# A change to a kernel

A Trainium2 kernel in raw Bass. Each change is traced through the code before it is run; then its result is given, and at the end why.

## The inputs

The reference program's inputs, by name, type and shape:

~~~text
x: float32 [3125, 256]
src: int32 [50000]
dst: int32 [50000]
edge_type_8: int32 [50000]
L0_gnn_W: float32 [8, 256, 256]
L0_gnn_W_root: float32 [256, 256]
L0_gnn_bias: float32 [256]
L0_ffn_Wr: float32 [256, 8]
L0_ffn_br: float32 [8]
L0_ffn_ln_g: float32 [8, 256]
L0_ffn_ln_b: float32 [8, 256]
L0_ffn_W1: float32 [8, 256, 1024]
L0_ffn_b1: float32 [8, 1024]
L0_ffn_W2: float32 [8, 1024, 256]
L0_ffn_b2: float32 [8, 256]
~~~

## The kernel

This version passes the check below. Parts that the changes do not touch are left out, as marked.

~~~python
from contextlib import ExitStack
import concourse.bass as bass
from concourse import mybir
P = 128
F32, F16 = mybir.dt.float32, mybir.dt.float16
I32, U32 = mybir.dt.int32, mybir.dt.uint32
ALU = mybir.AluOpType
ACT = mybir.ActivationFunctionType
AX = mybir.AxisListType
ENG = mybir.EngineType
ds = bass.ds
W_SCALE = 64.0
# ... lines 13 to 16 left out
def wait_from_first(eng, sem, value):
    if not (isinstance(value, int) and value <= 0):
        eng.wait_ge(sem, value)
def build(nc, a, out):
# ... lines 21 to 23 left out
    NX = a["L0_ffn_Wr"].shape[1]
# ... lines 25 to 27 left out
    ET = ceil_div(E, P)
    EC = ceil_div(ET, P)
    KC = D // P
    HC = H // P
    UNROLL = 8
    PAIRS = ET + NT - 1
    PW = ceil_div(PAIRS, UNROLL) * UNROLL
# ... lines 35 to 42 left out
    with ExitStack() as whole:
        def sem(name):
            return whole.enter_context(nc.semaphore(name))
        def sb(name, shape, dt, ctx=whole):
            return ctx.enter_context(nc.sbuf_tensor(name, shape, dt))
# ... lines 48 to 53 left out
        iota_row = sb("iota_row", [P, P], F32)
# ... lines 55 to 63 left out
        def link(dve, ins):
            done_steps[0] += 1
            ins.then_inc(steps, 1)
            dve.wait_ge(steps, done_steps[0])
# ... lines 68 to 73 left out
        dst_rel = sb("dst_rel", [P, PW], F32)
        weight = sb("weight", [P, PW], F32)
# ... lines 76 to 79 left out
        with ExitStack() as s2:
# ... lines 81 to 84 left out
            assert N <= 4096 and PAIRS < 2048
# ... lines 86 to 92 left out
            wgh = sb("wgh", [P, KC, RD], F16, s2)
            wgl = sb("wgl", [P, KC, RD], F16, s2)
            bias_row = sb("bias_row", [P, D], F32, s2)
            raw = sb("raw", [2 * KC * NX + HC * NX, P], F32, s2)
            xt = sb("xt", [P, 2, 2, KC * P], F16, s2)
# ... lines 98 to 107 left out
            dst_h, src_h, typ_h, off_h, tile_h = (sb(n, [P, EC, P], F16, s2) for n in ("dst_h", "src_h", "typ_h", "off_h", "tile_h"))
            ident_h = sb("ident_h", [P, P], F16, s2)
            cnt_f = sb("cnt_f", [P, EC, P], F32, s2)
            cnt_hi, cnt_lo = sb("cnt_hi", [P, EC, P], F16, s2), sb("cnt_lo", [P, EC, P], F16, s2)
            pair_hot = sb("pair_hot", [P, EC, PW], F16, s2)
            before_end = sb("before_end", [P, EC, PW], F16, s2)
# ... lines 114 to 168 left out
            with nc.Block() as block:
# ... lines 170 to 229 left out
                def _(pool):
# ... lines 231 to 233 left out
                    pool.affine_select(out=ident[:], in_=ones[:], compare_op=ALU.is_equal, fill=0.0,
                                       base=0, pattern=[[-1, P]], channel_multiplier=1).then_inc(consts_ready, 1)
                    pool.affine_select(out=ident_h[:], in_=ones[:], compare_op=ALU.is_equal, fill=0.0,
# ... lines 237 to 244 left out
                    pool.iota(iota_row[:], [[1, P]], base=0, channel_multiplier=0, **imp).then_inc(consts_ready, 1)
# ... lines 246 to 329 left out
                def _(act):
                    def normalize(t):
                        g, k = group_of(t)
                        act.wait_ge(shift_ready, g + 1)
                        nc.scalar.activation(xs[:, t, :], xs[:, t, :], ACT.Identity, bias=shift[g][:, k:k + 1],
                                             scale=rstd[g][:, k:k + 1]).then_inc(xn_made, 1)
# ... lines 336 to 338 left out
                    def weight_hi(q):
                        act.wait_ge(wg_loaded[q], 32 if q < NY else 16)
                        nc.scalar.activation(wgh[:, :, piece(q)], wg32[:, :, piece(q)], ACT.Copy, scale=W_SCALE).then_inc(wg_hi, 1)
                    def turned_hi(t):
                        act.wait_ge(turned, t + 1)
                        wait_from_first(act, root_made, t - 1)
                        nc.scalar.activation(xt[:, t % 2, 0, :], p_turn[t % 2][:, 0:D], ACT.Copy).then_inc(xt_hi, 1)
                    def evict(t, q):
                        act.wait_ge(y_made, NY * t + (q + 1))
                        nc.scalar.activation(ystage[:, t % 2, 2 * q:2 * q + 2, :],
                                             p_y[q][:, :].rearrange("p (r d) -> p r d", d=D),
                                             ACT.Copy, scale=1.0 / W_SCALE).then_inc(y_left, 1)
# ... lines 351 to 361 left out
                    for q in range(NY + 1):
                        weight_hi(q)
# ... lines 364 to 378 left out
                def _(dve):
# ... lines 380 to 396 left out
                    def weight_lo(q):
                        dve.wait_ge(wg_hi, q + 1)
                        V.scalar_tensor_tensor(wgl[:, :, piece(q)], wg32[:, :, piece(q)], W_SCALE, wgh[:, :, piece(q)],
# ... lines 400 to 404 left out
                    def evict(t, q):
                        dve.wait_ge(y_made, NY * t + (q + 1))
                        V.tensor_scalar(ystage[:, t % 2, 2 * q:2 * q + 2, :],
                                        p_y[q][:, :].rearrange("p (r d) -> p r d", d=D), 1.0 / W_SCALE,
                                        None, ALU.mult).then_inc(y_right, 1)
                    def keep_root(t):
                        dve.wait_ge(root_made, t + 1)
                        V.scalar_tensor_tensor(acc[:, t, :], p_root[:, 0:D], 1.0 / W_SCALE, bias_row[:],
                                               ALU.mult, ALU.add).then_inc(root_kept, 1)
                    def find_spans():
# ... lines 415 to 419 left out
                        V.tensor_scalar(is_last[:], tile_no[:], float(ET - 1), FAR, ALU.is_equal, ALU.mult)
# ... lines 421 to 456 left out
                    def keep_dst():
                        dve.wait_ge(dst_made, 1)
                        link(dve, V.tensor_scalar(rel_from[:], blk_f[:], -float(P), MID, ALU.mult, ALU.add))
                        V.tensor_tensor(dst_rel[:], rel_from[:], p_edge[:, 0:PW], ALU.add).then_inc(dst_kept, 1)
# ... lines 461 to 466 left out
                    def run_marks():
# ... lines 468 to 472 left out
                        V.tensor_tensor(same[:, 1:ET], run_dst[:, 1:ET], run_dst[:, 0:ET - 1], ALU.is_equal)
                        V.tensor_scalar(at_first[:], run_dst[:], run_dst[:, 0:1], None, ALU.is_equal)
                        V.tensor_scalar(at_last[:], run_dst[:], run_dst[:, ET - 1:ET], None, ALU.is_equal)
# ... lines 476 to 478 left out
                    def type_hots():
                        link(dve, V.tensor_tensor(type_hot[:], run_typ[:].unsqueeze(1).to_broadcast([P, R, ET]),
                                                  iota_rel[:].unsqueeze(2).to_broadcast([P, R, ET]), ALU.is_equal))
# ... lines 482 to 494 left out
                    def carry_masks():
                        dve.wait_ge(ends_made, 1)
                        V.scalar_tensor_tensor(from_left[:], p_edge[:, 0:P], run_dst[:, ET - 1:ET], lower[:], ALU.is_equal, ALU.mult)
                        link(dve, V.scalar_tensor_tensor(from_right[:], p_edge[:, P:2 * P], run_dst[:, 0:1], upper[:],
                                                         ALU.is_equal, ALU.mult))
# ... lines 500 to 518 left out
                    def weights():
                        dve.wait_ge(cnt_made, 1)
                        link(dve, V.tensor_scalar(cnt_one[:], p_edge[:, 0:PW], 1.0, None, ALU.max))
                        V.reciprocal(weight[:], cnt_one[:])
                    def keep_params():
                        dve.wait_ge(par_turned, 1)
                        V.tensor_copy(params[:], p_edge[:, 0:params.shape[1]]).then_inc(par_kept, 1)
                    V.memset(acc[:, NT, :], 0.0)
                    statistics(0)
                    shifts(0)
                    turned_lo(0)
                    for q in range(NY + 1):
                        weight_lo(q)
                    dve.wait_ge(bias_loaded, 16)
                    dve.wait_ge(consts_ready, 9)
                    for t in range(NT):
                        if t + 1 < NT:
                            turned_lo(t + 1)
                        wait_from_first(dve, y_stored[t % 2], 32 * (t // 2))
                        evict(t, 2)
                        evict(t, 3)
                        keep_root(t)
                        if t == 0:
                            statistics(1)
                            shifts(1)
                        if t == 1:
                            find_spans()
                        if t == 2:
                            statistics(2)
                        if t == 3:
                            shifts(2)
                            keep_rows()
                            run_marks()
                        if t == 4:
                            type_hots()
                        if t == 5:
                            find_begins()
                        if t == 6:
                            pair_hots()
                        if t == 7:
                            carry_masks()
                            statistics(3)
                        if t == 8:
                            shifts(3)
                            count_ahead(range(0, 2))
                        if t == 9:
                            keep_blocks()
                            count_ahead(range(2, 4))
                        if t == 10:
                            count_ahead(range(4, 7))
                        if t == 11:
                            keep_dst()
                            count_ahead(range(7, R))
                            count_behind(range(0, 1))
                        if t == 12:
                            count_behind(range(1, 4))
                        if t == 13:
                            keep_tiles()
                            count_behind(range(4, 6))
                        if t == 14:
                            count_behind(range(6, R))
                            ends_counts()
                        if t == 16:
                            keep_carried()
                            add_carried(ahead, 0, at_first)
                        if t == 17:
                            add_carried(behind, 1, at_last)
                        if t == 18:
                            link(dve, V.tensor_tensor(ahead[:], ahead[:], behind[:], ALU.add))
                        if t == 19:
                            keep_params()
                            link(dve, V.tensor_tensor(ahead[:], ahead[:], type_hot[:], ALU.mult))
                        if t == 20:
                            own_counts()
                        if t == 22:
                            split_counts()
                        if t == 23:
                            weights()
        w1h = sb("w1h", [P, KC * NX, H], F16)
        w1l = sb("w1l", [P, KC * NX, H], F16)
        w2 = sb("w2", [P, 2 * NX, HC // 2, 2, D], F16)
        TG = 5
        NG = NT // TG
        assert NT == TG * NG and NG % 2 == 1 and NG >= 3
        def row_group(t, n, ap):
            return ap[ds(t * P, n * P), :].rearrange("(t p) d -> p t d", p=P)
# ... lines 605 to 611 stand in the diff
            PIECES = 4 * KC * NX
# ... lines 613 to 618 stand in the diff
            p_sum = [ps(f"p_sum{k}", s3) for k in range(SUMS)]
            rows_in = [sem(f"edge_rows_in{u}") for u in range(UNITS)]
            hots_weighed, summed, added = sem("hots_weighed"), sem("summed"), sem("added")
            w_loaded = [sem("w_piece0_loaded"), sem("w_piece1_loaded")]
            w_hi, w_lo = sem("w_hi"), sem("w_lo")
            gather_clear, tiles_in = sem("gather_clear"), sem("tiles_in")
            w1_src = a["L0_ffn_W1"].rearrange("e (c k) h -> (e c) k h", k=P)
            w2_src = a["L0_ffn_W2"].rearrange("e (f q k) d -> (e f) k q d", f=2, k=P)
            assert LO_FROM + LO_EVERY * PIECES < PAIRS
            def w_part(n, part):
                i, half = n // 2 % (KC * NX), n % 2
                if n < PIECES // 2:
                    return (w1h, w1l)[part][:, i, half * HALF_H:(half + 1) * HALF_H]
                return w2[:, i, half * HC // 4:(half + 1) * HC // 4, part, :]
            def staged(n):
                return wstage[n % 2] if n < PIECES // 2 else wstage[n % 2].rearrange("p (q d) -> p q d", d=D)
            with nc.Block() as block:
                @block.sync
                def _(sp):
                    for t in range(0, ET, UNIT):
                        n = min(UNIT, ET - t)
                        sp.wait_ge(rows_in[t // UNIT % UNITS], 16 * (UNIT * (t // RING) + n))
                        sp.sem_inc(tiles_in, n)
                @block.gpsimd
                def _(pool):
                    for t in range(ET):
                        if t % UNIT == 0 and t + UNIT > RING:
                            pool.wait_ge(summed, t + UNIT - RING + NT - 1)
                            pool.sem_inc(gather_clear)
                        pool.indirect_dma_start(
                            out=gathered[:, (t + 1) % RING, :], out_offset=None, in_=y_table[:, :],
                            in_offset=bass.IndirectOffsetOnAxis(ap=row_idx[:, t:t + 1], axis=0),
                        ).then_inc(rows_in[t // UNIT % UNITS], 16)
                @block.scalar
                def _(act):
                    def load(n):
                        i, half = n // 2 % (KC * NX), n % 2
                        wait_from_first(act, w_lo, n - 1)
                        if n < PIECES // 2:
                            source = w1_src[i, :, half * HALF_H:(half + 1) * HALF_H]
# ... lines 659 to 673 stand in the diff
                        return nc.values_load_multi_w_load_instructions(
                            tile_need[0:1, p:p + UNROLL], engines=(ENG.PE,), min_val=0, max_val=ET,
                            skip_runtime_bounds_check_because="a tile's number and one")[1]
                    tiles_needed = pe.alloc_register("tiles_needed")
                    for p in range(PAIRS):
                        if p % UNROLL == 0:
                            need = tiles_of(p)
                        pe.wait_ge(hots_weighed, p + 1)
                        pe.reg_alu(tiles_needed, need[p % UNROLL], 1, ALU.max)
                        pe.wait_ge(tiles_in, tiles_needed)
                        wait_from_first(pe, added, p - SUMS + 1)
                        pe.matmul(p_sum[p % SUMS][:, 0:D], hot_w[:, p % HOTS, :],
                                  gathered[:, ds(need[p % UNROLL] % RING, 1), :].rearrange("p a d -> p (a d)"),
                                  start=True, stop=True).then_inc(summed, 1)
# ... lines 688 to 697 stand in the diff
                            skip_runtime_bounds_check_because="clamped to DUMMY on chip")[1]
                    def add(p, no):
                        dve.wait_ge(summed, p + 1)
                        wait_from_first(dve, added, p)
                        here = acc[:, ds(no, 1), :].rearrange("p a d -> p (a d)")
                        V.tensor_tensor(here, p_sum[p % SUMS][:, 0:D], here, ALU.add).then_inc(added, 1)
                    def weight_lo(n):
# ... lines 705 to 718 stand in the diff
        logits = sb("logits", [P, NT, NX], F32)
        slot_read = sb("slot_read", [P, ST], F32)
        slot_add = sb("slot_add", [P, ST], F32)
        tile_expert = sb("tile_expert", [P, ST], I32)
        b2_loaded = sem("b2_loaded")
        with ExitStack() as s4:
            def arr(name, shape, dt=F32):
                return sb(name, [P] + list(shape), dt, s4)
            x_in = arr("x_in", [2, TG, D])
            xn = arr("xn", [2, TG, D])
            xn_t = arr("xn_t", [4, D])
            stats, mv = arr("stats4", [TG, 6]), arr("mv4", [2, TG, 2])
            var_eps, std, rstd = (arr(n, [2, 2, TG]) for n in ("var_eps4", "std4", "rstd4"))
            shift, stretch = arr("shift", [2, TG]), arr("stretch", [NT])
            iota_e, iota_slot, trash = arr("iota_e", [NX]), arr("iota_slot", [ST]), arr("trash", [1])
            later_h, ones_h = arr("later_h", [P], F16), arr("ones_h", [P], F16)
            not_first = arr("not_first", [NX, NT])
            valid, far, tok_c = (arr(n, [NT]) for n in ("valid", "far", "tok_c"))
            hot_k = x_first_f[:, 0:2 * NT * NX].rearrange("p (k t e) -> p k t e", k=2, e=NX)
            top = [arr(f"top{k}", [NT]) for k in range(2)]
            rest, both, gate = (x_first_f[:, (2 + n) * NT * NX:(3 + n) * NT * NX].rearrange("p (t e) -> p t e", e=NX) for n in range(3))
            assert 5 * NT * NX <= TG * D
            which, gap, ratio, one_more = (arr(n, [NT]) for n in ("which", "gap", "ratio", "one_more"))
            wk = arr("wk", [2, NT])
            chosen = arr("chosen", [NX, NT], F16)
            rounded, tiles_f, end_e, begin_e = (arr(n, [NX]) for n in ("rounded", "tiles_f", "end_e", "begin_e"))
            where = arr("where", [2, NT])
            scaled, slot_no, slot_tile, slot_row = (arr(n, [2, NT]) for n in ("scaled", "slot_no", "slot_tile", "slot_row"))
            expert_f, expert_c = arr("expert_f", [ST]), arr("expert_c", [ST])
            x_in_f = x_in[:].rearrange("p b t d -> p (b t d)")
            HALF_N = float(N // 2)
            assert N // 2 + P < 2048
            ended = x_in_f[:, 0:ST * NX].rearrange("p (s e) -> p s e", e=NX)
            FREE, LN = ST * NX, NT * NX
            lower_than, cand = (x_in_f[:, FREE + n * LN:FREE + (n + 1) * LN].rearrange("p (t e) -> p t e", e=NX) for n in (0, 1))
            scan, place, place2 = (x_in_f[:, FREE + n * LN:FREE + (n + 1) * LN].rearrange("p (e t) -> p e t", e=NX) for n in (2, 3, 4))
            place_k = x_in_f[:, FREE + 5 * LN:FREE + 7 * LN].rearrange("p (k t e) -> p k t e", k=2, e=NX)
            row_hot, slot_hot = arr("row_hot", [2, TG, P], F16), arr("slot_hot", [2, TG, 2, ST], F16)
            used, token = arr("used", [ST]), arr("token", [ST])
            unused = arr("unused", [ST])
            p_turn = [ps(f"p_turn4{k}", s4) for k in range(2)]
            p_logit = [ps(f"p_logit{k}", s4) for k in range(2)]
            p_later, p_tot, p_slot = ps("p_later", s4), ps("p_tot", s4), ps("p_slot", s4)
            x1_ready, x1_stored = sem("x1_ready"), sem("x1_stored")
            xn_ready, xn_stored = sem("xn_ready"), [sem("xn_stored0"), sem("xn_stored1")]
            var_ready, root_ready, shift_ready = sem("var_ready4"), sem("root_ready4"), sem("shift_ready")
            turned, kept, tile_logit = sem("turned4"), sem("kept4"), sem("tile_logit")
            iotas_ready, gap_ready, ratio_ready = sem("iotas_ready"), sem("gap_ready"), sem("ratio_ready")
            gate_ready, gate_stored = sem("gate_ready"), sem("gate_stored")
            chosen_ready, ranks_ready = sem("chosen_ready"), sem("ranks_ready")
            tile_hots, row_hots, token_hots, hots_used = sem("tile_hots"), sem("row_hots"), sem("token_hots"), sem("hots_used")
            EARLY_T = (NG - 1) * TG
            with nc.Block() as block:
                @block.sync
                def _(sp):
                    def load(g):
                        par = g % 2
                        if g == NG - 1:
                            sp.dma_start(x_in[:, par, 0:TG - 1, :], row_group(g * TG, TG - 1, x)).then_inc(x_in_loaded[par], 16)
                            sp.dma_start(x_in[0:LAST, par, TG - 1, :], x[(NT - 1) * P:N, :]).then_inc(x_in_loaded[par], 16)
                        else:
                            sp.dma_start(x_in[:, par, :, :], row_group(g * TG, TG, x)).then_inc(x_in_loaded[par], 16)
                    load(1)
                    load(2)
                    for g in range(NG + 1):
                        if g < NG:
                            sp.wait_ge(x1_ready, g + 1)
                            if g > 0 and g + 2 < NG:
                                load(g + 2)
                            sp.dma_start(row_group(g * TG, TG, out), acc[:, g * TG:(g + 1) * TG, :]).then_inc(x1_stored, 16)
                        if g > 0:
                            sp.wait_ge(xn_ready, TG * g)
                            sp.dma_start(row_group((g - 1) * TG, TG, xn_table)[:, :, 0:D], xn[:, (g - 1) % 2, :, :]
                                         ).then_inc(xn_stored[(g - 1) % 2], 16)
                    sp.dma_start(out[NT * P:N + P, :], acc[0:N + P - NT * P, NT, :]).then_inc(x1_stored, 16)
                    sp.wait_ge(gate_ready, 1)
                    sp.dma_start(row_group(0, NT, xn_table)[:, :, D:D + NX], gate).then_inc(gate_stored, 16)
                    sp.wait_ge(x1_stored, 16 * (NG + 1))
                    sp.wait_ge(xn_stored[0], 16 * ((NG + 1) // 2))
                    sp.wait_ge(xn_stored[1], 16 * (NG // 2))
# ... lines 799 to 809 left out
                def _(act):
                    def normalize(g, t):
                        nc.scalar.activation(xn[:, g % 2, t, :], acc[:, g * TG + t, :], ACT.Identity,
                                             bias=shift[:, g % 2, t:t + 1], scale=rstd[:, g % 2, 1, t:t + 1]).then_inc(xn_ready, 1)
                    def keep(g, t):
# ... lines 815 to 817 left out
                        nc.scalar.activation(xn_t[:, n % 4, :], p_turn[n % 2][:, 0:D], ACT.Copy).then_inc(kept, 1)
# ... lines 819 to 834 left out
                    for u in range(2 * NG):
                        act.wait_ge(tile_hots, u + 1)
                        wait_from_first(act, hots_used, u - 1)
                        for t in range(TG):
                            no = u // 2 * TG + t
                            ins = nc.scalar.activation(slot_hot[:, u % 2, t, 1, :], slot_hot[:, u % 2, t, 0, :], ACT.Copy,
                                                       scale=tok_c[:, no:no + 1])
                        ins.then_inc(token_hots, 1)
                @block.tensor
                def _(pe):
# ... lines 845 to 853 left out
                    for n in range(NT):
# ... lines 855 to 857 left out
                        bank, at = divmod(n, EARLY_T)
# ... lines 859 to 876 left out
                def _(dve):
                    V = nc.vector
                    BIG = 12582912.0
                    def residual(g):
                        nodes = acc[:, g * TG:(g + 1) * TG, :]
                        if g == 0:
                            dve.wait_ge(x_first_loaded, 16)
                        else:
                            dve.wait_ge(x_in_loaded[g % 2], 16 * ((g - 1) // 2) + (32 if g == NG - 1 else 16))
                        nodes_x = x_in[:, g % 2, :, :] if g > 0 else x_first[:]
# ... lines 887 to 918 left out
                    def choose(first, end):
# ... lines 920 to 924 left out
                        for k, source in enumerate((logits, rest)):
# ... lines 926 to 929 left out
                            link(dve, V.tensor_tensor(hot_k[:, k, at, :], experts, per_tile(which[:, at]), ALU.is_equal))
# ... lines 931 to 974 left out
                    for u in range(2 * NG):
                        k, tiles = u % 2, slice(u // 2 * TG, (u // 2 + 1) * TG)
                        wait_from_first(dve, hots_used, u - 1)
                        V.tensor_tensor(slot_hot[:, k, :, 0, :], iota_slot[:].unsqueeze(1).to_broadcast([P, TG, ST]),
                                        slot_tile[:, k, tiles].unsqueeze(2).to_broadcast([P, TG, ST]),
                                        ALU.is_equal).then_inc(tile_hots, 1)
                        V.tensor_tensor(row_hot[:, k, :, :], iota_row[:].unsqueeze(1).to_broadcast([P, TG, P]),
                                        slot_row[:, k, tiles].unsqueeze(2).to_broadcast([P, TG, P]), ALU.is_equal
# ... lines 983 to 1001 left out
                    link(dve, V.tensor_scalar(unused[:], used[:], 0.0, trash[:, 0:1], ALU.is_equal, ALU.mult))
                    V.scalar_tensor_tensor(slot_add[:], token[:], -1.0, unused[:], ALU.add, ALU.add)
        with ExitStack() as s5:
# ... lines 1005 to 1011 left out
            xe_h = sb("xe_h", [P, 2, KC, P], F16, s5)
            xe_l = sb("xe_l", [P, 2, KC, P], F16, s5)
            h32 = sb("h32", [P, 2, HALF * P], F32, s5)
            h_h = sb("h_h", [P, 2, H], F16, s5)
            h_l = sb("h_l", [P, 2, H], F16, s5)
# ... lines 1017 to 1043 left out
            with nc.Block() as block:
# ... lines 1045 to 1080 left out
                def _(act):
                    def set_read(s, half, par):
                        if exists(s):
                            wait_from_first(act, rows_in[par], 16 * half)
                            nc.scalar.activation(read_now[:, par:par + 1], slot_read[:, ds(s, 1)], ACT.Copy).then_inc(read_set, 1)
                    def set_add(s, half, par):
                        if exists(s):
                            wait_from_first(act, y_added[par], 16 * half)
                            nc.scalar.activation(add_now[:, par:par + 1], slot_add[:, ds(s, 1)], ACT.Copy).then_inc(add_set, 1)
                    def x_hi(s, par):
                        if exists(s):
                            act.wait_ge(xe_made, KC * s + KC)
                            nc.scalar.activation(xe_h[:, par, :, :], xe[:], ACT.Copy).then_inc(xe_hi, 1)
                    def tick(s, half, par, expert):
                        set_read(s + 2, half + 1, par)
                        set_add(s - 2, half - 1, par)
                        for k in range(2):
                            act.wait_ge(hidden_made, 2 * s + (k + 1))
                            wait_from_first(act, h_ready, 2 * s - (1 - k))
                            for q in range(HALF):
                                ins = nc.scalar.activation(
                                    h32[:, k, q * P:(q + 1) * P], p_h[k][:, q * P:(q + 1) * P], ACT.Gelu,
                                    bias=params[:, ds(expert * HC + (B10 + k * HALF + q), 1)], scale=1.0 / W_SCALE)
# ... lines 1104 to 1108 left out
                            nc.scalar.activation(h_h[:, par, k * HALF * P:(k + 1) * HALF * P], h32[:, k, :], ACT.Copy).then_inc(h_hi, 1)
# ... lines 1110 to 1119 left out
                def _(pe):
# ... lines 1121 to 1126 left out
                    def up(s, par, expert, hc):
                        k, q = divmod(hc, HALF)
# ... lines 1129 to 1168 left out
                def _(dve):
# ... lines 1170 to 1182 left out
                    def weigh(s, half, par, expert):
                        if exists(s):
                            dve.wait_ge(y_made, s + 1)
                            if s == 0:
                                dve.wait_ge(b2_loaded, 16)
                            wait_from_first(dve, y_ready, s)
                            V.scalar_tensor_tensor(y_lo[:], p_y[par][:, D:2 * D], 1.0 / W_SCALE,
                                                   b2_rows[:, ds(expert, 1), :].rearrange("p a d -> p (a d)"),
                                                   ALU.mult, ALU.add).then_inc(y_lo_made, 1)
                            dve.wait_ge(y_lo_made, s + 1)
                            V.scalar_tensor_tensor(y0[:], p_y[par][:, 0:D], 1.0 / W_SCALE, y_lo[:],
                                                   ALU.mult, ALU.add).then_inc(y_part, 1)
                            dve.wait_ge(y_part, s + 1)
                            wait_from_first(dve, y_added[par], 16 * half)
                            V.tensor_scalar(y[:, par, :], y0[:], gate_now[:, s % 4:s % 4 + 1], None, ALU.mult).then_inc(y_ready, 1)
# ... lines 1198 to 1201 left out
                    def tick(s, half, par, before, expert, after):
# ... lines 1203 to 1205 left out
                        weigh(s - 1, half - 1 + par, 1 - par, before)
# ... lines 1207 to 1215 left out
                    weigh(ST - 1, (ST - 1) // 2, (ST - 1) % 2, last[0])
# ... lines 1217 to 1231 left out
~~~

## The check

Each version is built for the chip and then run in the instruction-level simulator with its race detector on. The run must end, and the outputs must be finite and agree with the reference within bounds. A version can fail by a data race, a semaphore race, a deadlock, NaN or inf, wrong values, a read of memory that it has not written, or a refusal by the build. The simulator fills memory that was never written with NaN and refuses most reads of bytes that still belong to an earlier tile.

## Change 1, to the kernel above

~~~diff
--- before.py
+++ after.py
@@ -605,7 +605,7 @@
         x_first = sb("x_first", [P, TG, D], F32)
         x_in_loaded, x_first_loaded = [sem("x_in_loaded0"), sem("x_in_loaded1")], sem("x_first_loaded")
         with ExitStack() as s3:
-            UNIT, HOTS, SUMS = 2, 8, 4
+            UNIT, HOTS, ONES, SUMS = 2, 6, 4, 4
             UNITS = RING // UNIT
             AHEAD = 6
             HALF_H = H // 2
@@ -613,6 +613,10 @@
             LO_FROM, LO_EVERY = 6, 5
             gathered = sb("gathered", [P, RING, D], F32, s3)
             hot_w = sb("hot_w", [P, HOTS, P], F32, s3)
+            hot_one = sb("hot_one", [P, ONES, P], F16, s3)
+            iota_h = sb("iota_h", [P, P], F16, s3)
+            LOAD_AFTER = 2
+            hots_made = sem("hots_made")
             x_first_f = x_first[:].rearrange("p t d -> p (t d)")
             wstage = [x_first_f[:, k * HALF_H:(k + 1) * HALF_H] for k in range(2)]
             assert 2 * HALF_H <= TG * D
@@ -659,15 +663,26 @@
                         else:
                             source = w2_src[i, :, half * HC // 4:(half + 1) * HC // 4, :]
                         act.dma_start(staged(n), source).then_inc(w_loaded[n % 2], 16)
+                    def weigh(p):
+                        act.wait_ge(hots_made, p + 1)
+                        wait_from_first(act, summed, p - HOTS + 1)
+                        nc.scalar.activation(hot_w[:, p % HOTS, :], hot_one[:, p % ONES, :], ACT.Copy,
+                                             scale=weight[:, p:p + 1]).then_inc(hots_weighed, 1)
+                    def weight_hi(n):
+                        act.wait_ge(w_loaded[n % 2], 16 * (n // 2) + 16)
+                        nc.scalar.activation(w_part(n, 0), staged(n), ACT.Copy, scale=W_SCALE).then_inc(w_hi, 1)
                     load(0)
                     load(1)
-                    for n in range(PIECES):
-                        act.wait_ge(w_loaded[n % 2], 16 * (n // 2) + 16)
-                        nc.scalar.activation(w_part(n, 0), staged(n), ACT.Copy, scale=W_SCALE).then_inc(w_hi, 1)
-                        if n + 2 < PIECES:
+                    for p in range(PAIRS):
+                        n, off = divmod(p - LO_FROM, LO_EVERY)
+                        if off == 0 and 0 <= n < PIECES:
+                            weight_hi(n)
+                        weigh(p)
+                        if off == LOAD_AFTER and 0 <= n < PIECES - 2:
                             load(n + 2)
-                    act.wait_ge(w_lo, PIECES)
-                    act.dma_start(x_first[:], row_group(0, TG, x)).then_inc(x_first_loaded, 16)
+                        if p == LO_FROM + LO_EVERY * PIECES + 8:
+                            act.wait_ge(w_lo, PIECES)
+                            act.dma_start(x_first[:], row_group(0, TG, x)).then_inc(x_first_loaded, 16)
                 @block.tensor
                 def _(pe):
                     def tiles_of(p):
@@ -688,10 +703,10 @@
                 @block.vector
                 def _(dve):
                     V = nc.vector
-                    def weigh(p):
-                        wait_from_first(dve, summed, p - HOTS + 1)
-                        V.tensor_scalar(hot_w[:, p % HOTS, :], iota_row[:], dst_rel[:, p:p + 1], weight[:, p:p + 1],
-                                        ALU.is_equal, ALU.mult).then_inc(hots_weighed, 1)
+                    def find(p):
+                        wait_from_first(dve, hots_weighed, p - ONES + 1)
+                        V.tensor_scalar(hot_one[:, p % ONES, :], iota_h[:], dst_rel[:, p:p + 1], None,
+                                        ALU.is_equal).then_inc(hots_made, 1)
                     def blocks_of(p):
                         return nc.values_load_multi_w_load_instructions(
                             blk[0:1, p:p + UNROLL], engines=(ENG.DVE,), min_val=0, max_val=DUMMY,
@@ -705,14 +720,15 @@
                         dve.wait_ge(w_hi, n + 1)
                         V.scalar_tensor_tensor(w_part(n, 1), staged(n), W_SCALE, w_part(n, 0),
                                                ALU.mult, ALU.subtract).then_inc(w_lo, 1)
+                    link(dve, V.tensor_copy(iota_h[:], iota_row[:]))
                     for p in range(AHEAD):
-                        weigh(p)
+                        find(p)
                     for p in range(PAIRS):
                         if p % UNROLL == 0:
                             nos = blocks_of(p)
                         add(p, nos[p % UNROLL])
                         if p + AHEAD < PAIRS:
-                            weigh(p + AHEAD)
+                            find(p + AHEAD)
                         n, off = divmod(p - LO_FROM, LO_EVERY)
                         if off == 0 and 0 <= n < PIECES:
                             weight_lo(n)
~~~

### Trace

**Step 1. Hunks in order.**
- H1: `HOTS` goes from 8 to 6 and `ONES` = 4 is new. `SUMS` stays 4.
- H2: `hot_one` [P, 4, P] F16, `iota_h` [P, P] F16, `LOAD_AFTER` = 2 and semaphore `hots_made` are new.
- H3: ScalarE gets `weigh(p)` (reads `hot_one` and `weight`, writes `hot_w`, increments `hots_weighed`). `weight_hi(n)`, `load(n + 2)` and the `x_first` load move into the loop over pairs.
- H4: VectorE's `weigh` becomes `find(p)`, which writes `hot_one` and increments `hots_made`.
- H5: a linked copy into `iota_h` is added, and `find` takes the place of `weigh` in both loops.

**Step 2. Sizes.** `p_y[q]` viewed as "(r d)" with two r in a bank suggests D = 256, so KC = 2. Four q pieces of 128 in `p_h` suggest HC = 8, H = 1024 and HALF_H = 512. The t branches reach 23, NT = 5·NG with NG odd and N ≤ 4096, so NT = 25. NX is limited by 5·25·NX ≤ 1280; 8 is plausible, giving PIECES = 64. These are estimates; the lines for N, D, H and NT are left out. The dependency checks below do not need them.

**Step 3. Space.** `hot_w` shrinks from 8·512 = 4096 to 3072 bytes per partition. `hot_one` adds 4·256 = 1024 and `iota_h` adds 256. Net growth is 256 bytes. RING is in left-out lines, so the total cannot be formed. No printed line shows an overflow.

**Step 4. Who writes `iota_h`, and is it exact?** `link(dve, V.tensor_copy(iota_h[:], iota_row[:]))` writes all P columns, increments `steps` and waits for it on VectorE before `find(0)`. The same-engine read-after-write that the Trainium skill's VectorE page warns of is therefore covered by a semaphore. Only VectorE calls `link` in the printed lines, with `done_steps` carried on. Values 0 to 127 are exact in F16. The comparison runs in fp32 against the F32 scalar `dst_rel[:, p:p + 1]`, so matches are as before. The result 0 or 1 is exact in F16.

**Step 5. Operand legality.** `tensor_scalar(..., None, ALU.is_equal)` has the form of `at_first`. `ACT.Copy` with a [P, 1] `scale` has the form of `slot_hot[:, u % 2, t, 1, :]` with `tok_c`. F16 in and F32 out, both in SBUF, suits ScalarE, which computes in fp32. One times an fp32 weight is that weight, and zero times a finite weight is zero. `cnt_one` is at least 1, so `weight` is finite. `hot_w` stays F32 beside F32 `gathered` in the matmul.

**Step 6. Does ScalarE see `weight` written?** It used to be read by VectorE, and now another engine reads it. `V.reciprocal(weight[:], cnt_one[:])` has no increment, but it lies in an earlier `nc.Block()`. Across that same boundary PE reads `tile_need` and Pool reads `row_idx` with no printed wait, so the design takes the block end as a join. The reciprocal covers all PW columns and p < PAIRS ≤ PW.

**Step 7. `hot_one` slots.** `find(p)` waits `hots_weighed` ≥ p − 3, hence weigh(p−4), the last reader of slot p % 4.
- find(0..3) need nothing.
- find(4) needs 1, and find(5) needs 2, which ScalarE supplies from `hots_made` 1 and 2.
- find(16) needs 13, so weigh(12) has read slot 0.

The reader waits `hots_made` ≥ p + 1. Both directions are held.

**Step 8. `hot_w` slots.** weigh(p) waits `summed` ≥ p − 5. At p = 6 this is 1, so matmul 0 has finished with slot 0. At p = 20 it is 15, so matmul 14 has finished with slot 2. PE waits `hots_weighed` ≥ p + 1. No slot is rewritten early.

**Step 9. Can ScalarE and VectorE block each other at `load`?** `AHEAD` = 6 exceeds `ONES` = 4, so this is the tight place. load(n + 2) comes after weigh(8 + 5n) and waits `w_lo` ≥ n + 1. weight_lo(n) comes in VectorE's trip 6 + 5n, after find(12 + 5n), which waits `hots_weighed` ≥ 9 + 5n.
- n = 0: load(2) follows weigh(8). find(12) needs 9, which is met by weigh(0..8). weight_lo(0) then needs `w_hi` 1, issued before weigh(6).
- n = 1: load(3) follows weigh(13). find(17) needs 14, met.
- n = 61: load(63) follows weigh(313). find(317) needs 314, met.

The count meets with nothing to spare. One trip earlier would close a cycle, but this one does not.

**Step 10. The remaining edges of that trip.** weigh(8) needs find(8), done in VectorE's trip 2, and `summed` 3. add(6) needs matmul 6, which needs weigh(6) and `added` ≥ 3, reached at add(2). All lie earlier than the blocked point. weight_hi(n) at trip 6 + 5n waits for load(n), issued at trip 6 + 5(n−2) + 2, or at the start for n = 0 and 1. Pool's gathers wait only on `summed`, with an unchanged formula, and neither ScalarE nor VectorE waits on Pool directly.

**Step 11. Staging buffer.** load(n + 2) overwrites `staged(n)`. `w_lo` ≥ n + 1 means weight_lo(n) has read it, and that waited `w_hi` n + 1, so weight_hi(n) has read it too. `w_loaded[n % 2]` has only one DMA in flight, because load(n) had landed before weight_hi(n). The 16 and 32 thresholds are unambiguous. Negative n from `divmod` at p < 6 is excluded by `0 <= n`. The guard `n < PIECES - 2` makes load(PIECES − 1) the last one.

**Step 12. Is `x_first` always loaded?** It is now issued only at p == LO_FROM + LO_EVERY·PIECES + 8, which is 334 by the estimate. The assert gives only 326 < PAIRS. If PAIRS were 327 to 334, `dve.wait_ge(x_first_loaded, 16)` would hang. PAIRS = ET + 24, and E is in left-out lines, so this is left open here. It needs ET inside a band eight wide just above the assert, and no printed line puts it there. At that trip `w_lo` ≥ 64 is reachable: weight_lo(63) is in trip 321, after find(327) needing `hots_weighed` 324.

**Step 13. Semaphore owners.** `hots_weighed` is now incremented by ScalarE only, `hots_made` by VectorE only, `summed` by PE only. Each grows monotonically by one, and no wait can be met by a stranger.

**Step 14. Weighing.** The riskiest new access is ScalarE's `hot_w` write, closed by `wait_from_first(act, summed, p - HOTS + 1)`. The riskiest order is load(n + 2) against find(12 + 5n), closed by `LOAD_AFTER = 2` coming after `weigh(p)`. What remains open is the unseen PAIRS against the added 8, and the 256 bytes. The forecast is that the version passes; if not, a hang on `x_first_loaded` is the likeliest failure.

Verdict before the run: it passes the check (chance of passing: 86 in 100).

### Result

The version passed the check. It also gave the right result on a Trainium2 chip.

## Why change 1 passed

A near version deadlocked:

~~~text
DeadlockException: Deadlock detected!
simulate(): machine quiescent with 44 timeline(s) still parked — deadlock:
  core 0 I-17332: parked on SemWait { wait: SyncWait { sync_type: semaphore, id: 189, ant_name: Some("x1_ready"), wait_mode: sem_ge_imm, wait_value: Some(1), wait_reg: None }, receive_overhead_ns: 0 }
  core 0 I-17371: parked on SemWait { wait: SyncWait { sync_type: semaphore, id: 194, ant_name: Some("var_ready4"), wait_mode: sem_ge_imm, wait_value: Some(1), wait_reg: None }, receive_overhead_ns: 8 }
[cut]
~~~

From that version to this one:

~~~diff
--- before.py
+++ after.py
@@ -681,4 +681,7 @@
                         if off == LOAD_AFTER and 0 <= n < PIECES - 2:
                             load(n + 2)
+                        if p == LO_FROM + LO_EVERY * PIECES + 8:
+                            act.wait_ge(w_lo, PIECES)
+                            act.dma_start(x_first[:], row_group(0, TG, x)).then_inc(x_first_loaded, 16)
                 @block.tensor
                 def _(pe):
~~~

The change deletes the old tail that loaded `x_first` and puts the load inside ScalarE's pair loop, under `if p == LO_FROM + LO_EVERY * PIECES + 8:`. In the next block VectorE's `residual(0)` begins with `dve.wait_ge(x_first_loaded, 16)`, and this DMA is its only printed source of increments. The near version differs by just these three lines. Its message shows waits for `x1_ready` at 1 and `var_ready4` at 1 parked. Both fit a `residual(0)` that never finished, and the wait on `x_first_loaded` itself probably lies in the cut part. The rule is in the code: a wait needs an increment that is actually issued.

`act.wait_ge(w_lo, PIECES)` also keeps the DMA off `wstage`, which is a view of `x_first`, until the last `weight_lo` has read it.

The other tight place is the ScalarE and VectorE loop. `load(n + 2)` waits for `w_lo` n + 1, and `weight_lo(n)` stands behind `find(12 + 5n)`, which needs `hots_weighed` 9 + 5n. With `LOAD_AFTER = 2` placed after `weigh(p)`, exactly 9 + 5n have been issued. An earlier placement of the load was not run.

The trace in hindsight. Step 12 decided it: it followed the moved load to the wait on `x_first_loaded`, which is where the near version most likely stopped. Step 9 closed the other possible cycle, and its counts 8 + 5n and 9 + 5n recount correctly. Steps 2 and 12 rested on a guess for D, H, NX and PIECES; the lines for D, H and E are left out. The pass settles step 12's doubt, as `p` does reach the trigger and so PAIRS exceeds `LO_FROM + LO_EVERY * PIECES + 8`. It also settles step 3, as the added 256 bytes per partition fit. The hang that step 12 named as possible, with PAIRS too small for the trigger, is absent from the passing version at these sizes; the printed assert alone would still allow it.

To carry over. When a DMA that a later block waits for is moved from a loop's tail to one chosen trip inside it, check that the load is still issued, that the trip lies within the loop's range, and that its buffer's earlier readers have finished.
